# Splitting the row-of-scores load into a separate maximum load and a row load, and sharing the layer normalisation between the Scalar and GpSimd engines

A Trainium2 kernel in raw Bass, reviewed for correctness before it was run.

## The reference

~~~python
import numpy as np
import jax
import jax.numpy as jnp
def _softmax(x, axis=-1):
    return jax.nn.softmax(x, axis=axis)
def _gelu(x):
    return jax.nn.gelu(x, approximate=True)
def _silu(x):
    return jax.nn.silu(x)
def _sigmoid(x):
    return jax.nn.sigmoid(x)
def _layernorm(x, axis=-1, eps=1e-05):
    m = jnp.mean(x, axis=axis, keepdims=True)
    v = jnp.var(x, axis=axis, keepdims=True)
    return (x - m) / jnp.sqrt(v + eps)
def _scatter_add(tgt, idx, src, axis=0):
    return tgt.at[idx].add(src)
def _segment_sum(src, seg, n):
    return jax.ops.segment_sum(src, seg, n)
kernel_name = 'mk_adj_preln_d2_adj_r2_321b0d'
def setup_inputs(seed: int=0):
    np.random.seed(seed)
    _w = jnp.asarray
    def _rec_inputs():
        import jax
        import jax.numpy as jnp
        _gk = jax.random.key(seed)
        x = -0.0002928 + 1 * jax.random.normal(jax.random.fold_in(_gk, 1), (8, 1024, 128), jnp.float32)
        _a = jax.random.bernoulli(jax.random.fold_in(_gk, 2), 0.015625, (8, 1024, 1024))
        adj = _a.astype(jnp.int32)
        return (x, adj)
    x, adj = _rec_inputs()
    def _L0_gnn_setup():
        import jax, jax.numpy as jnp
        import numpy as np
        IN_F = 128
        OUT_F = 128
        ALPHA = 0.2
        def _xavier(key, shape, gain=1.414):
            fan_in, fan_out = (shape[0], shape[1])
            limit = gain * np.sqrt(6.0 / (fan_in + fan_out))
            return jax.random.uniform(key, shape, jnp.float32, -limit, limit)
        key = jax.random.key(seed)
        k1, k2, k3, k4 = jax.random.split(key, 4)
        B, N = (8, 1024)
        h = jax.random.normal(k1, (B, N, IN_F), jnp.float32)
        adj = jax.random.randint(k2, (B, N, N), 0, 2, jnp.int32)
        W = _xavier(k3, (IN_F, OUT_F))
        a = _xavier(k4, (2 * OUT_F, 1))
        return {'h': h, 'adj': adj, 'W': W, 'a': a}
    _L0_gnn_all = _L0_gnn_setup()
    _L0_gnn_in = {k: v for k, v in _L0_gnn_all.items() if k in ('W', 'a')}
    del _L0_gnn_all
    def _L1_gnn_setup():
        import jax, jax.numpy as jnp
        import numpy as np
        NEG_INF = -1000000000.0
        LEAKY_SLOPE = 0.2
        key = jax.random.key(seed)
        k1, k2, k3, k4 = jax.random.split(key, 4)
        B, N, D_in, D_out = (8, 1024, 128, 128)
        x = jax.random.normal(k1, (B, N, D_in), dtype=jnp.float32)
        adj_matrix = jax.random.randint(k2, (B, N, N), 0, 2, dtype=jnp.int32)
        W = jax.random.normal(k3, (D_out, D_in), dtype=jnp.float32) / np.sqrt(D_in)
        a = jax.random.normal(k4, (1, 2 * D_out), dtype=jnp.float32) / np.sqrt(2 * D_out)
        return {'x': x, 'adj_matrix': adj_matrix, 'W': W, 'a': a}
    _L1_gnn_all = _L1_gnn_setup()
    _L1_gnn_in = {k: v for k, v in _L1_gnn_all.items() if k in ('W', 'a')}
    del _L1_gnn_all
    return {'x': x, 'adj': adj, 'L0_gnn_W': _L0_gnn_in['W'], 'L0_gnn_a': _L0_gnn_in['a'], 'L1_gnn_W': _L1_gnn_in['W'], 'L1_gnn_a': _L1_gnn_in['a']}
def reference(x, adj, L0_gnn_W, L0_gnn_a, L1_gnn_W, L1_gnn_a):
    import jax
    import jax.numpy as jnp
    def _L0_gnn_ref(h, adj, W, a):
        import jax, jax.numpy as jnp
        import numpy as np
        IN_F = 128
        OUT_F = 128
        ALPHA = 0.2
        def _xavier(key, shape, gain=1.414):
            fan_in, fan_out = (shape[0], shape[1])
            limit = gain * np.sqrt(6.0 / (fan_in + fan_out))
            return jax.random.uniform(key, shape, jnp.float32, -limit, limit)
        Wh = jnp.einsum('bni,io->bno', h, W)
        a1 = a[:OUT_F, 0]
        a2 = a[OUT_F:, 0]
        e1 = Wh @ a1
        e2 = Wh @ a2
        e = e1[:, :, None] + e2[:, None, :]
        e = jnp.where(e > 0, e, ALPHA * e)
        neg = jnp.float32(-9000000000000000.0)
        scores = jnp.where(adj > 0, e, neg)
        attention = jax.nn.softmax(scores, axis=2)
        h_prime = jnp.einsum('bnm,bmo->bno', attention, Wh)
        return jax.nn.elu(h_prime)
    def _L1_gnn_ref(x, adj_matrix, W, a):
        import jax, jax.numpy as jnp
        import numpy as np
        NEG_INF = -1000000000.0
        LEAKY_SLOPE = 0.2
        h = jnp.einsum('bnd,od->bno', x, W)
        D = h.shape[-1]
        a_left, a_right = (a[0, :D], a[0, D:])
        e = (h @ a_left)[:, :, None] + (h @ a_right)[:, None, :]
        e = jnp.where(e > 0, e, LEAKY_SLOPE * e)
        e = jnp.where(adj_matrix == 0, NEG_INF, e)
        alpha = jax.nn.softmax(e, axis=-1)
        return jnp.einsum('bij,bjd->bid', alpha, h)
    h = jnp.maximum(_layernorm(x, axis=-1), 0.0)
    x = x + _L0_gnn_ref(h, adj, L0_gnn_W, L0_gnn_a)
    h = jnp.maximum(_layernorm(x, axis=-1), 0.0)
    x = x + _L1_gnn_ref(h, adj, L1_gnn_W, L1_gnn_a)
    return x
_drawn_inputs = setup_inputs
def setup_inputs(seed=0):
    import zlib
    import numpy as np
    out = dict(_drawn_inputs(seed))
    spreads = {}
    factors = {}
    for name, (base, spread) in spreads.items():
        noise = np.random.default_rng([zlib.crc32(name.encode()), seed]).standard_normal(out[name].shape)
        drawn = base * np.exp(spread * noise) if base else spread * noise
        out[name] = jnp.asarray(drawn.astype(out[name].dtype))
    for name, factor in factors.items():
        out[name] = (out[name] * factor).astype(out[name].dtype)
    return out
~~~

## The kernel before

This version passed the check below.

Parts that the change does not touch are left out, as marked.

~~~python
from contextlib import ExitStack
import concourse.bass as bass
from concourse import mybir
P = 128
F32 = mybir.dt.float32
I32 = mybir.dt.int32
ALU = mybir.AluOpType
ACT = mybir.ActivationFunctionType
AX_X = mybir.AxisListType.X
SLOPE = 0.2
EPS = 1e-5
EMPTY = 2.0 ** -112
Q_SCALE = 2.0 ** 80
def gat_two_layers(nc, x, adj, w0, w0t, a0, w1, w1t, a1, r_rows, out):
    B, T, _, N = adj.shape
    D = x.shape[2]
    C = D + 1
    E = D + 2
    BANK = 512
    NB = 3
    HALF = T // 2
    ADJ_SLOTS = 3
    LAST = 2 * B - 1
    LAST_SPLIT = T // 2
    WARM = (16, 4)
    EARLY_STATS = (1, 5, T)
    FIRST_PARTS = [(0, 1), (1, 2), (2, 4), (4, 6), (6, 8)]
    DRAIN = 2
    POOL_TILE = T
    bank_of = [(i // NB, i % NB) for i in range(T)]
    tiles_in = [NB, NB, T - 2 * NB]
    stages = [(l, b) for l in range(2) for b in range(B)]
    stage_of = {lb: n for n, lb in enumerate(stages)}
    SPREAD = (1,)
    last_parts = [(0, 3), (3, 5), (5, 6), (6, 7), (7, 8)]
    xv = x.rearrange("b (p t) d -> b p (t d)", t=T)
    ov = out.rearrange("b (p t) d -> b p (t d)", t=T)
    with ExitStack() as ctx:
        def sb(name, shape, dt=F32):
            return ctx.enter_context(nc.sbuf_tensor(name, shape, dt))
        def ps(name, shape):
            return ctx.enter_context(nc.psum_tensor(name, shape, F32))
        def sem(name):
            return ctx.enter_context(nc.semaphore(name))
# ... lines 45 to 64 left out
        q_rstd = sb("q_rstd", [P, T])
        xn = sb("xn", [P, T, D])
        hT = sb("hT", [P, T * P])
        hsums = sb("hsums", [P, 2, P])
        u_sums = sb("u_sums", [2, C])
        wh = sb("wh", [P, 2, T, C])
        ecol = sb("ecol", [P, T, 2])
        e_pair = sb("e_pair", [P, 2, T + 1])
        e_row = e_pair[:, 0, :]
        e2 = e_pair[:, 1, 0:T]
        emax = sb("emax", [P, 1])
        cmax = sb("cmax", [P, 1])
        zrow = sb("zrow", [P, T])
        from_max = sb("from_max", [P, T])
        sqr = sb("sqr", [P, 2, 3, T])
        row_r = sb("row_r", [P, 2, N])
        ROW = N + P
        in_row = sb("in_row", [P, ROW + 2 * C])
        row_parts = in_row[:, 0:ROW].rearrange("q (p t) -> q t p", t=T + 1)
        u_rows = in_row[:, ROW:ROW + 2 * C].rearrange("p (s c) -> p s c", s=2)
        uniform = sb("uniform", [P, 2, C])
        pbuf = sb("pbuf", [P, T, N])
        accs = sb("accs", [P, T, C])
        rec = sb("rec", [P, T])
        ex = sb("ex", [P, T, D])
        hp = accs[:, :, 0:D]
        acc = ps("acc", [P, NB, BANK])
        prj = ps("prj", [P, NB, BANK])
        tp = ps("tp", [P, 2 * BANK])
        HSUM0 = acc[:, NB - 1, 384:512]
        ROW0 = acc[:, 1, 0:P]
        WA = (prj[:, 0, 0:2], acc[:, 1, 0:2])
        UPAIR = tp[0:2, BANK:BANK + D]
        row_mem = nc.dram_tensor("row_mem", (ROW + 2 * C,), F32, kind="Internal").ap()
        TURNED = (tp[:, 0:2 * P], tp[:, BANK:BANK + 2 * P], acc[:, 1, 0:2 * P], acc[:, 2, 0:2 * P])
        USUM = prj[:, NB - 1, tiles_in[-1] * E:tiles_in[-1] * E + D]
        w_in = [sem(f"w_in{l}") for l in range(2)]
        x_half = sem("x_half")
        x_in = [sem(f"x_in{b}") for b in range(B)]
        adj_in = [[sem(f"adj_in{s}_{k}") for k in range(T // 2)] for s in range(ADJ_SLOTS)]
        out_stored = [sem(f"out_stored{b}") for b in range(B)]
        const_set = sem("const_set")
        sums_cleared = sem("sums_cleared")
        wa_done = [sem(f"wa_done{l}") for l in range(2)]
        wext_ready = [sem(f"wext_ready{l}") for l in range(2)]
        bn_half = sem("bn_half")
# ... lines 111 to 140 left out
        xn_ready = sem("xn_ready")
        tr_done = sem("tr_done")
        hT_ready = sem("hT_ready")
        prj_done = sem("prj_done")
        e_copied = sem("e_copied")
        wh_ready = sem("wh_ready")
        emax_ready = sem("emax_ready")
        emax_spread = sem("emax_spread")
        cmax_ready = sem("cmax_ready")
        z_ready = sem("z_ready")
        args_ready = sem("args_ready")
        sqr_ready = sem("sqr_ready")
        q_ready = sem("q_ready")
        row_added = sem("row_added")
        row_sorted = sem("row_sorted")
        r_written = sem("r_written")
        row_in = sem("row_in")
        p_ready = sem("p_ready")
        p_used = sem("p_used")
        acc_done = sem("acc_done")
        acc_copied = sem("acc_copied")
        rec_ready = sem("rec_ready")
        hp_ready = sem("hp_ready")
        hp_free = sem("hp_free")
        ex_ready = sem("ex_ready")
        elu_ready = sem("elu_ready")
        x1_ready = sem("x1_ready")
        seeded_last = sem("seeded_last")
        last_ready = sem("last_ready")
        def x_at(b):
            s = b * T * D
            return x_sb[:, s:s + T * D]
        def x3_at(b):
            return x_at(b).rearrange("p (t d) -> p t d", t=T)
        def adj_at(n, t):
            s = ((n % ADJ_SLOTS) * T + t) * N
            return adj_sb[:, s:s + N]
        def pool_round(m):
            return m if m < 2 else m - 1
        def spread_rows(m):
            return len([k for k in SPREAD if k < m])
        def loaded_rows(m):
            return len([k for k in range(1, m + 1) if k not in SPREAD])
        def e_copies(m):
            return 3 * m + 3 if m < 2 else 2 * m + 4
        def written(m):
            return loaded_rows(m) + (m - 1) // 2
        def hsum_of(n):
            return hsums[:, (n // 2) % 2, n % 2:n % 2 + 1]
        def uniform_of(e):
            return uniform[:, e, :] if e < 2 else u_rows[:, e % 2, :]
        def xn_before(m):
            return T * m - HALF
        block = ctx.enter_context(nc.Block())
        @block.sync
        def _(sp):
            def load_x(b):
                sp.dma_start(x_at(b), xv[b]).then_inc(x_in[b], 16)
            def load_adj(n, k):
                if n >= ADJ_SLOTS:
                    sp.wait_ge(p_ready, T * (n - ADJ_SLOTS) + 2 * k + 2)
                s = ((n % ADJ_SLOTS) * T + 2 * k) * N
                sp.dma_start(adj_sb[:, s:s + 2 * N].rearrange("p (t n) -> p t n", t=2),
                             adj[stages[n][1], 2 * k:2 * k + 2].rearrange("t p n -> p t n")
                             ).then_inc(adj_in[n % ADJ_SLOTS][k], 16)
            def load_row(m):
                k = loaded_rows(m)
                sp.wait_ge(emax_ready, m + 1)
                if k > 1:
                    sp.wait_ge(row_in, 16 * (k - 1))
                sp.dma_start(row_mem[0:ROW].rearrange("(p t) -> p t", t=T + 1),
                             e_row).then_inc(r_written, 16)
                if m % 2 == 1:
                    sp.wait_ge(u_copied, m // 2)
                    sp.dma_start(row_mem[ROW:ROW + 2 * C].rearrange("(s c) -> s c", s=2),
                                 u_sums[:, :]).then_inc(r_written, 16)
                sp.wait_ge(r_written, 16 * written(m))
                if k > 1:
                    sp.wait_ge(row_sorted, k - 1)
                sp.wait_ge(acc_copied, NB * (m - 1))
                if m % 2 == 0:
                    sp.dma_start(in_row[:, 0:ROW], row_mem[0:ROW].partition_broadcast(P)
                                 ).then_inc(row_in, 16)
                else:
                    sp.dma_start(in_row[:, :], row_mem.partition_broadcast(P)).then_inc(row_in, 16)
            def store(b):
                sp.wait_ge(hp_free, stage_of[1, b] + 1)
                sp.dma_start(ov[b], x_at(b)).then_inc(out_stored[b], 16)
            sp.dma_start(x_sb[:, 0:HALF * D], xv[0][:, 0:HALF * D]).then_inc(x_half, 16)
            sp.dma_start(w_tr[:, 0, :], w0t).then_inc(wa_in, 16)
            sp.dma_start(a_cols[:, 0, :], a0).then_inc(wa_in, 16)
            sp.dma_start(w_ext[:, 0, 0:D], w0).then_inc(w_in[0], 16)
            load_x(1)
            for k in range(2):
# ... lines 235 to 254 left out
            for k, (lo, hi) in enumerate(last_parts):
                sp.wait_ge(last_ready, k + 1)
                sp.dma_start(ov[B - 1][:, lo * D:hi * D],
                             x_at(B - 1)[:, lo * D:hi * D]).then_inc(out_stored[B - 1], 16)
            for b in range(B):
                sp.wait_ge(out_stored[b], 16 * (len(last_parts) if b == B - 1 else 1))
        @block.gpsimd
        def _(pool):
            def centre(m):
                pool.wait_ge(bn_done, m + 1)
                nc.gpsimd.tensor_tensor(mean2[:, :], stats[:, :, 1], stats[:, :, 4],
                                        ALU.add).then_inc(pool_halves, 1)
                pool.wait_ge(pool_halves, 3 * pool_round(m))
                nc.gpsimd.tensor_scalar(negmean[:, :], mean2[:, :], -0.5, None,
                                        ALU.mult).then_inc(pool_means, 1)
            def variance(m):
                k = pool_round(m)
                pool.wait_ge(bn_done, m + 1)
                nc.gpsimd.tensor_tensor(mdiff[:, :], stats[:, :, 1], stats[:, :, 4],
                                        ALU.subtract).then_inc(pool_halves, 1)
                nc.gpsimd.tensor_tensor(m2sum[:, :], stats[:, :, 2], stats[:, :, 5],
                                        ALU.add).then_inc(pool_halves, 1)
                pool.wait_ge(pool_halves, 3 * k + 2)
                nc.gpsimd.tensor_tensor(between[:, :], mdiff[:, :], mdiff[:, :],
                                        ALU.mult).then_inc(pool_means, 1)
                nc.gpsimd.tensor_scalar(m2sum[:, :], m2sum[:, :], D * EPS, 4.0 / D, ALU.add,
                                        ALU.mult).then_inc(pool_means, 1)
                pool.wait_ge(pool_means, 3 * k + 2)
                nc.gpsimd.tensor_tensor(vareps[:, :], m2sum[:, :], between[:, :],
                                        ALU.add).then_inc(vareps_ready, 1)
            def normaliser(m):
                pool.wait_ge(vareps_ready, m + 1)
                if m > 1:
                    pool.wait_ge(xn_ready, xn_before(m))
                nc.gpsimd.tensor_tensor(rstd[:, :], vareps[:, :], neg_half[:, :],
                                        ALU.pow).then_inc(rstd_ready, 1)
                pool.wait_ge(rstd_ready, m)
                nc.gpsimd.tensor_tensor(shift[:, :], negmean[:, :], rstd[:, :],
                                        ALU.mult).then_inc(shift_ready, 1)
            def scale_wh_pool(m):
                pool.wait_ge(q_known, m + 1)
                nc.gpsimd.tensor_scalar(wh[:, m % 2, :, D], sqr[:, m % 2, 1, :], Q_SCALE, None,
                                        ALU.mult).then_inc(q_ready, 1)
                pool.wait_ge(q_ready, m + 1)
                for t in range(POOL_TILE, T):
                    k, s = bank_of[t]
                    nc.gpsimd.tensor_scalar(wh[:, m % 2, t, 0:D], prj[:, k, s * E:s * E + D],
                                            wh[:, m % 2, t, D:C], None,
                                            ALU.mult).then_inc(wh_ready, 1)
            nc.gpsimd.memset(ident[:, :], 0.0).then_inc(const_set, 1)
            pool.wait_ge(const_set, 1)
            nc.gpsimd.affine_select(out=ident[:, :], in_=ident[:, :],
                                    compare_op=ALU.not_equal, fill=1.0, base=0,
                                    pattern=[[-1, P]], channel_multiplier=1).then_inc(const_set, 1)
            nc.gpsimd.memset(neg_half[:, :], -0.5).then_inc(const_set, 1)
            nc.gpsimd.memset(uniform[:, :, D:C], EMPTY * N).then_inc(const_set, 1)
            nc.gpsimd.memset(u_sums[:, D:C], EMPTY * N).then_inc(const_set, 1)
            nc.gpsimd.memset(hsums[:, :, :], 0.0).then_inc(sums_cleared, 1)
            pool.wait_ge(const_set, 5)
            variance(0)
            pool.wait_ge(std0_ready, 1)
            pool.wait_ge(xn_ready, HALF)
            pool.wait_ge(xn_dve, HALF)
            for m in range(1, LAST + 1):
                if m != 2:
                    centre(m)
                    variance(m)
                normaliser(m)
                if m > 2:
                    scale_wh_pool(m - 1)
            scale_wh_pool(LAST)
        @block.scalar
        def _(act):
            def centre_first():
                act.wait_ge(mean0_ready, 1)
                src = x3_at(0)
                for t in range(HALF):
                    nc.scalar.activation(xn[:, t, :], src[:, t, :], ACT.Relu,
                                         bias=negmean[:, t:t + 1]).then_inc(xn_ready, 1)
            def copy_wa(l):
                act.wait_ge(wa_done[l], 1)
                nc.scalar.activation(w_ext[:, l, D:E], WA[l], ACT.Copy).then_inc(wext_ready[l], 1)
            def copy_hT_first(k):
# ... lines 338 to 358 left out
            def scale_wh_first(tiles):
# ... lines 360 to 362 left out
                for t in tiles:
                    k, s = bank_of[t]
                    nc.scalar.activation(wh[:, 0, t, 0:D], prj[:, k, s * E:s * E + D], ACT.Copy,
                                         scale=q_rstd[:, t:t + 1]).then_inc(wh_ready, 1)
            def normalise(m, tiles=range(T)):
                if tiles[0] == 0:
                    act.wait_ge(tr_done, m)
                    act.wait_ge(shift_ready, m)
                    nc.scalar.activation(act_gate[:, :], shift[:, 0:1], ACT.Copy)
                src = x3_at(stages[m][1])
                for t in tiles:
                    nc.scalar.activation(xn[:, t, :], src[:, t, :], ACT.Identity,
                                         bias=shift[:, t:t + 1],
                                         scale=rstd[:, t:t + 1]).then_inc(xn_ready, 1)
            def copy_hT(m):
                act.wait_ge(tr_done, m + 1)
                if m // 2 == 2:
                    act.wait_ge(prj_done, 2)
# ... lines 381 to 384 left out
            def exps(m):
# ... lines 386 to 393 left out
                if m > 0:
                    act.wait_ge(q_known, m + 1)
                    nc.scalar.mul(wh[:, m % 2, :, D], sqr[:, m % 2, 1, :],
                                  Q_SCALE).then_inc(q_ready, 1)
            def exps_later(m):
                act.wait_ge(args_ready, m + 1)
                nc.scalar.activation(sqr[:, m % 2, 1, :], from_max[:, :], ACT.Exp,
                                     scale=SLOPE).then_inc(q_known, 1)
                nc.scalar.activation(sqr[:, m % 2, 0, :], from_max[:, :], ACT.Exp,
                                     scale=1.0 - SLOPE).then_inc(sqr_ready, 1)
            def scale_wh(m, tiles=range(T)):
                act.wait_ge(q_ready, m + 1)
                for t in tiles:
                    k, s = bank_of[t]
                    nc.scalar.activation(wh[:, m % 2, t, 0:D], prj[:, k, s * E:s * E + D],
                                         ACT.Copy,
                                         scale=wh[:, m % 2, t, D:C]).then_inc(wh_ready, 1)
            def copy_row(m):
                k = spread_rows(m)
                for h in range(2):
                    act.wait_ge(row_spread, 2 * k + h + 1)
                    cols = slice(h * (N // 2), (h + 1) * (N // 2))
                    nc.scalar.activation(row_r[:, m % 2, cols], tp[:, cols],
                                         ACT.Copy).then_inc(row_copied, 1)
            def make_row(m):
                k = loaded_rows(m)
                act.wait_ge(row_in, 16 * k)
                act.wait_ge(cmax_ready, m + 1)
                act.wait_ge(p_ready, T * (m - 1))
                nc.scalar.activation(row_r[:, m % 2, :].rearrange("q (t p) -> q t p", t=T),
                                     row_parts[:, 0:T, :], ACT.Relu,
                                     bias=cmax[:, 0:1]).then_inc(row_added, 1)
                act.wait_ge(row_added, k)
                nc.scalar.activation(row_r[:, m % 2, :], row_r[:, m % 2, :], ACT.Exp,
                                     scale=SLOPE - 1.0).then_inc(row_sorted, 1)
            def scale_accs(e):
                act.wait_ge(rec_ready, e + 1)
                for t in range(T):
                    op = nc.scalar.activation(hp[:, t, :], hp[:, t, :], ACT.Copy,
                                              scale=rec[:, t:t + 1])
                op.then_inc(hp_ready, 1)
            def elu_exp(e):
                l, b = stages[e]
                act.wait_ge(hp_ready, e + 1)
                if b > 0:
# ... lines 439 to 443 left out
            def seed_last():
                act.wait_ge(wh_ready, T * LAST + T)
                act.wait_ge(e_copied, e_copies(LAST))
                act.wait_ge(row_in, 16 * loaded_rows(LAST))
                for k in range(len(last_parts) - NB):
                    nc.scalar.activation(prj[:, k, 0:C], uniform_of(LAST), ACT.Copy).then_inc(seeded_last, 1)
            half = slice(HALF * D, T * D)
            nc.scalar.dma_start(x_sb[:, half], xv[0][:, half]).then_inc(x_in[0], 16)
# ... lines 452 to 477 left out
            copy_row(1)
            scale_wh(1)
            copy_hT(2)
            for n in range(1, LAST + 1):
                elu = stages[n - 1][0] == 0
                if n == LAST:
                    seed_last()
                scale_accs(n - 1)
                if n < LAST:
                    if elu:
                        elu_exp(n - 1)
                    if n + 2 <= LAST:
                        normalise(n + 2)
                    exps_later(n + 1)
                    make_row(n + 1)
                    scale_wh(n + 1, range(POOL_TILE))
                if n + 2 <= LAST:
                    copy_hT(n + 2)
        @block.vector
        def _(dve):
            def means_first(lo, hi, k):
                nc.vector.tensor_tensor(mean2[:, lo:hi], stats[:, lo:hi, 1], stats[:, lo:hi, 4],
                                        ALU.add).then_inc(mean0_sum, 1)
                dve.wait_ge(mean0_sum, k + 1)
                nc.vector.tensor_scalar(negmean[:, lo:hi], mean2[:, lo:hi], -0.5, None,
                                        ALU.mult).then_inc(mean0_ready, 1)
            def statistics_first():
                src = x3_at(0)
                dve.wait_ge(x_half, 16)
                nc.vector.memset(gate[:, :], 0.0)
                for t in range(HALF):
                    st = nc.vector.bn_stats(stats[:, t, :], src[:, t, :])
                st.then_inc(bn_half, 1)
                dve.wait_ge(bn_half, 1)
# ... lines 512 to 520 left out
                for t in range(HALF, T):
                    nc.vector.tensor_scalar(xn[:, t, :], src[:, t, :], negmean[:, t:t + 1], 0.0,
                                            ALU.add, ALU.max).then_inc(xn_dve, 1)
            def statistics_second(tiles):
                src = x3_at(1)
# ... lines 526 to 545 left out
            def moments(m):
                dve.wait_ge(bn_done, m + 1)
                dve.wait_ge(shift_ready, m - 1)
                nc.vector.tensor_tensor(mdiff[:, :], stats[:, :, 1], stats[:, :, 4],
                                        ALU.subtract).then_inc(halves_done, 1)
                nc.vector.scalar_tensor_tensor(m2sum[:, :], stats[:, :, 2], D * EPS, stats[:, :, 5],
                                               ALU.add, ALU.add).then_inc(halves_done, 1)
                nc.vector.tensor_tensor(mean2[:, :], stats[:, :, 1], stats[:, :, 4],
                                        ALU.add).then_inc(halves_done, 1)
                dve.wait_ge(halves_done, 3)
                nc.vector.tensor_tensor(between[:, :], mdiff[:, :], mdiff[:, :],
                                        ALU.mult).then_inc(mean_ready, 1)
                nc.vector.tensor_scalar(negmean[:, :], mean2[:, :], -0.5, None,
                                        ALU.mult).then_inc(mean_ready, 1)
                dve.wait_ge(mean_ready, 2)
                nc.vector.scalar_tensor_tensor(vareps[:, :], m2sum[:, :], 4.0 / D, between[:, :],
                                               ALU.mult, ALU.add).then_inc(vareps_ready, 1)
            def copy_e_first():
                dve.wait_ge(prj_done, 1)
                dve.wait_ge(rstd0_ready, 1)
                for lo, hi, k0, k1 in ((0, 2 * NB, 0, 2), (2 * NB, T, 2, NB)):
# ... lines 567 to 569 left out
                    nc.vector.tensor_tensor(
                        ecol[:, lo:hi, :].rearrange("p (b s) e -> p b s e", b=k1 - k0), raw,
                        by.unsqueeze(3).to_broadcast([P, k1 - k0, w, 2]),
                        ALU.mult).then_inc(e_copied, 1)
                dve.wait_ge(e_copied, 2)
                nc.vector.tensor_reduce(emax[:, :], ecol[:, :, 1], AX_X, ALU.max).then_inc(emax_ready, 1)
            def uniform_first():
                dve.wait_ge(usum_done, 1)
                nc.vector.tensor_scalar(uniform[:, 0, 0:D], USUM, EMPTY, None,
                                        ALU.mult).then_inc(e_copied, 1)
            def copy_e(m):
                dve.wait_ge(prj_done, m + 1)
# ... lines 582 to 586 left out
                nc.vector.tensor_scalar(uniform[:, m, 0:D], USUM, EMPTY, None,
                                        ALU.mult).then_inc(e_copied, 1)
                dve.wait_ge(e_copied, e_copies(m))
                nc.vector.tensor_reduce(emax[:, :], ecol[:, :, 1], AX_X, ALU.max).then_inc(emax_ready, 1)
            def copy_e_later(m):
                dve.wait_ge(prj_done, m + 1)
# ... lines 593 to 599 left out
                nc.vector.tensor_reduce(e_row[:, T:T + 1], e2, AX_X,
                                        ALU.max).then_inc(emax_ready, 1)
            def copy_u(n):
                k = n // 2
                dve.wait_ge(upair_done, k)
                if k > 1:
                    dve.wait_ge(r_written, 16 * written(n - 1))
                nc.vector.tensor_scalar(u_sums[:, 0:D], UPAIR, EMPTY, None,
                                        ALU.mult).then_inc(u_copied, 1)
            def exp_args_first():
                dve.wait_ge(emax_spread, 1)
                nc.vector.tensor_reduce(cmax[:, :], tp[:, 0:P], AX_X, ALU.max).then_inc(cmax_ready, 1)
                dve.wait_ge(cmax_ready, 1)
                nc.vector.tensor_scalar(zrow[:, :], ecol[:, :, 0], cmax[:, 0:1], 0.0, ALU.add,
                                        ALU.max).then_inc(z_ready, 1)
                nc.vector.tensor_scalar(from_max[:, :], ecol[:, :, 1], cmax[:, 0:1], None,
                                        ALU.subtract).then_inc(args_ready, 1)
            def exp_args(m):
                dve.wait_ge(emax_spread, m + 1)
                nc.vector.tensor_reduce(cmax[:, :], tp[:, 0:P], AX_X, ALU.max).then_inc(cmax_ready, 1)
                dve.wait_ge(cmax_ready, m + 1)
                nc.vector.tensor_scalar(zrow[:, :], ecol[:, :, 0], cmax[:, 0:1], 0.0, ALU.add,
                                        ALU.max).then_inc(z_ready, 1)
                nc.vector.tensor_scalar(from_max[:, :], ecol[:, :, 1], cmax[:, 0:1], None,
                                        ALU.subtract).then_inc(args_ready, 1)
            def exp_args_later(m):
                dve.wait_ge(row_in, 16 * loaded_rows(m))
                nc.vector.tensor_reduce(cmax[:, :], row_parts[:, T, :], AX_X,
                                        ALU.max).then_inc(cmax_ready, 1)
                dve.wait_ge(cmax_ready, m + 1)
                nc.vector.tensor_scalar(from_max[:, :], e2, cmax[:, 0:1], None,
                                        ALU.subtract).then_inc(args_ready, 1)
            def masks_first():
                dve.wait_ge(adj_in[0][0], 16)
                dve.wait_ge(sqr_ready, 1)
                for q, (lo, hi) in enumerate(FIRST_PARTS):
                    cols = slice(lo * P, hi * P)
                    if lo in (0, 1, HALF):
                        dve.wait_ge(r_spread, (0, 1, HALF).index(lo) + 1)
                    nc.vector.scalar_tensor_tensor(
                        pbuf[:, 0, cols], ROW0 if lo == 0 else tp[:, cols], sqr[:, 0, 0, 0:1], adj_at(0, 0)[:, cols],
                        ALU.max, ALU.min).then_inc(p_part if hi < T else p_ready, 1)
                for h in range(2):
                    cols = slice(h * (N // 2), (h + 1) * (N // 2))
                    dve.wait_ge(row0_ready, h + 1)
                    nc.vector.scalar_tensor_tensor(
                        pbuf[:, 1, cols], row_r[:, 0, cols], sqr[:, 0, 0, 1:2],
                        adj_at(0, 1)[:, cols],
                        ALU.max, ALU.min).then_inc(p_part if h == 0 else p_ready, 1)
            def masks(n, tiles):
                for t in tiles:
                    dve.wait_ge(adj_in[n % ADJ_SLOTS][t // 2], 16 * (n // ADJ_SLOTS + 1))
                    if n == 0:
                        dve.wait_ge(row0_ready, 2)
                    elif t == 0:
# ... lines 655 to 657 left out
                        else:
                            dve.wait_ge(row_sorted, loaded_rows(n))
                    nc.vector.scalar_tensor_tensor(pbuf[:, t, :], row_r[:, n % 2, :],
                                                   sqr[:, n % 2, 0, t:t + 1], adj_at(n, t),
                                                   ALU.max, ALU.min).then_inc(p_ready, 1)
            def copy_acc(e, k):
                if k == 0 and e > 0:
                    dve.wait_ge(hp_free, e)
                if k == 0 and e > 1:
                    dve.wait_ge(row_in, 16 * loaded_rows(e + 1 - e % 2))
                dve.wait_ge(acc_done, NB * e + k + 1)
                w = tiles_in[k]
                nc.vector.tensor_tensor(
                    accs[:, k * NB:k * NB + w, :],
                    acc[:, k, 0:w * C].rearrange("p (s c) -> p s c", c=C),
                    uniform_of(e).unsqueeze(1).to_broadcast([P, w, C]),
                    ALU.add).then_inc(acc_copied, 1)
            def take_acc(e):
                for k in range(NB):
# ... lines 677 to 684 left out
            def add_x(b):
                e = stage_of[0, b]
                dve.wait_ge(hp_free, e + 1)
                nc.vector.tensor_tensor(x3_at(b), x3_at(b), ex[:, :, :],
                                        ALU.add).then_inc(x1_ready, 1)
            def add_hp(b):
                e = stage_of[1, b]
                dve.wait_ge(hp_ready, e + 1)
                nc.vector.tensor_tensor(x3_at(b), hp, x3_at(b), ALU.add).then_inc(hp_free, 1)
            def last():
                x_out = x3_at(B - 1)
                for k, (lo, hi) in enumerate(last_parts):
                    dve.wait_ge(acc_done, NB * LAST + k + 1)
                    w = hi - lo
                    if k < NB:
                        nc.vector.tensor_tensor(
                            accs[:, lo:hi, :],
                            acc[:, k, 0:w * C].rearrange("p (s c) -> p s c", c=C),
                            uniform_of(LAST).unsqueeze(1).to_broadcast([P, w, C]),
                            ALU.add).then_inc(acc_copied, 1)
                        dve.wait_ge(acc_copied, NB * LAST + k + 1)
                        sums, den = accs[:, lo:hi, 0:D], accs[:, lo:hi, D]
# ... lines 707 to 717 left out
            statistics_second(range(EARLY_STATS[0]))
            dve.wait_ge(tr_done, 1)
            nc.vector.tensor_copy(hT[:, 6 * P:T * P], TURNED[3]).then_inc(hT_dve, 1)
            dve.wait_ge(std0_ready, 1)
# ... lines 722 to 727 left out
            nc.vector.scalar_tensor_tensor(q_rstd[:, :], sqr[:, 0, 1, :], Q_SCALE, rstd0[:, :],
                                           ALU.mult, ALU.mult).then_inc(q_rstd_ready, 1)
            nc.vector.tensor_scalar(wh[:, 0, :, D], sqr[:, 0, 1, :], Q_SCALE, None,
                                    ALU.mult).then_inc(q_ready, 1)
            masks_first()
            masks(0, (2,))
# ... lines 734 to 736 left out
            moments(2)
            masks(0, (4, 5))
            copy_e(1)
            masks(0, (6,))
            exp_args(1)
            masks(0, (7,))
            statistics(3)
            for n in range(1, LAST):
                l, b = stages[n - 1]
                masks(n, range(DRAIN))
                take_acc(n - 1)
                copy_e_later(n + 1)
                if n % 2 == 0:
                    copy_u(n)
                masks(n, range(DRAIN, 6))
                if l == 0:
                    add_elu(b)
                    masks(n, (6,))
                    add_x(b)
                    exp_args_later(n + 1)
                    masks(n, (7,))
                else:
                    add_hp(b)
                    masks(n, (6,))
                    exp_args_later(n + 1)
                    masks(n, (7,))
                if n + 3 <= LAST:
                    statistics(n + 3)
            masks(LAST, range(DRAIN))
            take_acc(LAST - 1)
            masks(LAST, range(DRAIN, 5))
            add_hp(B - 2)
            masks(LAST, (5, 6, 7))
            last()
        @block.tensor
        def _(pe):
            def keep_warm(count):
                for _ in range(count):
# ... lines 775 to 782 left out
            def turn(t):
                return nc.tensor.transpose(tp[:, t * P:(t + 1) * P], xn[:, t, :], ident[:, :])
            def turn_pair(k):
                for t in (2 * k, 2 * k + 1):
                    if t < HALF:
                        pe.wait_ge(xn_ready, t + 1)
                    else:
                        pe.wait_ge(xn_dve, t - HALF + 1)
                    mm = nc.tensor.transpose(TURNED[k][:, (t % 2) * P:(t % 2 + 1) * P], xn[:, t, :],
                                             ident[:, :])
                mm.then_inc(tr_pair if k < 3 else tr_done, 1)
            def transposes(m):
                if m == 1:
                    pe.wait_ge(p_ready, 1)
                    pe.wait_ge(row0_ready, 2)
                elif m - 1 in SPREAD:
                    pe.wait_ge(row_copied, 2 * spread_rows(m))
                pe.wait_ge(xn_ready, xn_before(m + 1))
                if m > 3:
                    pe.wait_ge(u_copied, (m - 2) // 2)
                for t in range(T):
                    mm = turn(t)
                mm.then_inc(tr_done, 1)
            def project_first(tiles):
                if tiles[0] == 0:
                    pe.wait_ge(w_in[0], 16)
                    pe.wait_ge(wext_ready[0], 1)
                for t in tiles:
                    k, s = bank_of[t]
                    if t < HALF:
                        pe.wait_ge(hT_pair, t // 2 + 1)
# ... lines 814 to 835 left out
            def project(m):
                l = stages[m][0]
                pe.wait_ge(hT_ready, m + 1)
                pe.wait_ge(wh_ready, T * m)
                if m == 1:
                    pe.wait_ge(e_copied, 3)
# ... lines 842 to 857 left out
            def spread_emax(m):
                pe.wait_ge(emax_ready, m + 1)
                nc.tensor.transpose(tp[:, 0:P], emax[:, 0:1].to_broadcast([P, P]),
                                    ident[:, :]).then_inc(emax_spread, 1)
# ... lines 862 to 887 left out
            def attend(n, tiles):
                for t in tiles:
                    if n == 0:
                        pe.wait_ge(q_ready, 1)
                        pe.wait_ge(wh_ready, t + 1)
                    elif t == 0:
                        pe.wait_ge(wh_ready, T * n + T)
                    in_parts = n == 0 and t < 2
                    if not in_parts:
# ... lines 897 to 970 left out
def kernel(x, adj, L0_gnn_W, L0_gnn_a, L1_gnn_W, L1_gnn_a):
# ... lines 972 to 986 left out
    for name, a in ins.items():
        a = np.ascontiguousarray(a)
        arrays[f"in_{name}"] = a
        aps.append(nc.dram_tensor(f"in_{name}", a.shape, mybir.dt.from_np(a.dtype),
                                  kind="ExternalInput").ap())
    r_rows = nc.dram_tensor("r_rows", (t, P), F32, kind="Internal").ap()
    res = nc.dram_tensor("out_x", x.shape, F32, kind="ExternalOutput").ap()
# ... lines 994 to 997 left out
~~~

## The change

The change shortens the path from the projected attention scores to the exponentials of a stage. The per-partition maxima travel through their own small DRAM buffer `emax_mem` and arrive in `in_emax`, so `exp_args_later` can run before the full row lands and earlier in the Vector engine's loop. GpSimd takes tiles `POOL_TILE` to `T` of the normalisation through `normalise_pool`, counted by `xn_pool`. The Scalar engine scales the first half of `wh` before it builds the row.

~~~diff
--- before.py
+++ after.py
@@ -25,9 +25,9 @@
     WARM = (16, 4)
     EARLY_STATS = (1, 5, T)
     FIRST_PARTS = [(0, 1), (1, 2), (2, 4), (4, 6), (6, 8)]
     DRAIN = 2
-    POOL_TILE = T
+    POOL_TILE = 5
     bank_of = [(i // NB, i % NB) for i in range(T)]
     tiles_in = [NB, NB, T - 2 * NB]
     stages = [(l, b) for l in range(2) for b in range(B)]
     stage_of = {lb: n for n, lb in enumerate(stages)}
@@ -77,12 +77,12 @@
         zrow = sb("zrow", [P, T])
         from_max = sb("from_max", [P, T])
         sqr = sb("sqr", [P, 2, 3, T])
         row_r = sb("row_r", [P, 2, N])
-        ROW = N + P
-        in_row = sb("in_row", [P, ROW + 2 * C])
-        row_parts = in_row[:, 0:ROW].rearrange("q (p t) -> q t p", t=T + 1)
-        u_rows = in_row[:, ROW:ROW + 2 * C].rearrange("p (s c) -> p s c", s=2)
+        in_emax = sb("in_emax", [P, P])
+        in_row = sb("in_row", [P, N + 2 * C])
+        row_by_node = in_row[:, 0:N]
+        u_rows = in_row[:, N:N + 2 * C].rearrange("p (s c) -> p s c", s=2)
         uniform = sb("uniform", [P, 2, C])
         pbuf = sb("pbuf", [P, T, N])
         accs = sb("accs", [P, T, C])
         rec = sb("rec", [P, T])
@@ -94,9 +94,10 @@
         HSUM0 = acc[:, NB - 1, 384:512]
         ROW0 = acc[:, 1, 0:P]
         WA = (prj[:, 0, 0:2], acc[:, 1, 0:2])
         UPAIR = tp[0:2, BANK:BANK + D]
-        row_mem = nc.dram_tensor("row_mem", (ROW + 2 * C,), F32, kind="Internal").ap()
+        emax_mem = nc.dram_tensor("emax_mem", (P, 1), F32, kind="Internal").ap()
+        row_mem = nc.dram_tensor("row_mem", (N + 2 * C,), F32, kind="Internal").ap()
         TURNED = (tp[:, 0:2 * P], tp[:, BANK:BANK + 2 * P], acc[:, 1, 0:2 * P], acc[:, 2, 0:2 * P])
         USUM = prj[:, NB - 1, tiles_in[-1] * E:tiles_in[-1] * E + D]
         w_in = [sem(f"w_in{l}") for l in range(2)]
         x_half = sem("x_half")
@@ -154,8 +155,11 @@
         row_added = sem("row_added")
         row_sorted = sem("row_sorted")
         r_written = sem("r_written")
         row_in = sem("row_in")
+        emax_written = sem("emax_written")
+        emax_in = sem("emax_in")
+        xn_pool = sem("xn_pool")
         p_ready = sem("p_ready")
         p_used = sem("p_used")
         acc_done = sem("acc_done")
         acc_copied = sem("acc_copied")
@@ -189,9 +193,9 @@
             return hsums[:, (n // 2) % 2, n % 2:n % 2 + 1]
         def uniform_of(e):
             return uniform[:, e, :] if e < 2 else u_rows[:, e % 2, :]
         def xn_before(m):
-            return T * m - HALF
+            return T * min(m, 3) - HALF + POOL_TILE * max(m - 3, 0)
         block = ctx.enter_context(nc.Block())
         @block.sync
         def _(sp):
             def load_x(b):
@@ -204,23 +208,28 @@
                              adj[stages[n][1], 2 * k:2 * k + 2].rearrange("t p n -> p t n")
                              ).then_inc(adj_in[n % ADJ_SLOTS][k], 16)
             def load_row(m):
                 k = loaded_rows(m)
-                sp.wait_ge(emax_ready, m + 1)
                 if k > 1:
+                    sp.wait_ge(emax_in, 16 * (k - 1))
                     sp.wait_ge(row_in, 16 * (k - 1))
-                sp.dma_start(row_mem[0:ROW].rearrange("(p t) -> p t", t=T + 1),
-                             e_row).then_inc(r_written, 16)
+                sp.dma_start(emax_mem[:, :], e_row[:, T:T + 1]).then_inc(emax_written, 16)
+                sp.dma_start(row_mem[0:N].rearrange("(p t) -> p t", t=T),
+                             e_row[:, 0:T]).then_inc(r_written, 16)
                 if m % 2 == 1:
                     sp.wait_ge(u_copied, m // 2)
-                    sp.dma_start(row_mem[ROW:ROW + 2 * C].rearrange("(s c) -> s c", s=2),
+                    sp.dma_start(row_mem[N:N + 2 * C].rearrange("(s c) -> s c", s=2),
                                  u_sums[:, :]).then_inc(r_written, 16)
+                sp.wait_ge(emax_written, 16 * k)
+                sp.wait_ge(cmax_ready, m)
+                sp.dma_start(in_emax[:, :], emax_mem.rearrange("p o -> (p o)").partition_broadcast(P)
+                             ).then_inc(emax_in, 16)
                 sp.wait_ge(r_written, 16 * written(m))
                 if k > 1:
                     sp.wait_ge(row_sorted, k - 1)
                 sp.wait_ge(acc_copied, NB * (m - 1))
                 if m % 2 == 0:
-                    sp.dma_start(in_row[:, 0:ROW], row_mem[0:ROW].partition_broadcast(P)
+                    sp.dma_start(row_by_node, row_mem[0:N].partition_broadcast(P)
                                  ).then_inc(row_in, 16)
                 else:
                     sp.dma_start(in_row[:, :], row_mem.partition_broadcast(P)).then_inc(row_in, 16)
             def store(b):
@@ -290,18 +299,20 @@
                                         ALU.pow).then_inc(rstd_ready, 1)
                 pool.wait_ge(rstd_ready, m)
                 nc.gpsimd.tensor_tensor(shift[:, :], negmean[:, :], rstd[:, :],
                                         ALU.mult).then_inc(shift_ready, 1)
-            def scale_wh_pool(m):
+            def normalise_pool(m):
+                pool.wait_ge(shift_ready, m)
+                pool.wait_ge(tr_done, m)
+                src = x3_at(stages[m][1])
+                for t in range(POOL_TILE, T):
+                    nc.gpsimd.tensor_scalar(xn[:, t, :], src[:, t, :], rstd[:, t:t + 1],
+                                            shift[:, t:t + 1], ALU.mult,
+                                            ALU.add).then_inc(xn_pool, 1)
+            def last_column(m):
                 pool.wait_ge(q_known, m + 1)
                 nc.gpsimd.tensor_scalar(wh[:, m % 2, :, D], sqr[:, m % 2, 1, :], Q_SCALE, None,
                                         ALU.mult).then_inc(q_ready, 1)
-                pool.wait_ge(q_ready, m + 1)
-                for t in range(POOL_TILE, T):
-                    k, s = bank_of[t]
-                    nc.gpsimd.tensor_scalar(wh[:, m % 2, t, 0:D], prj[:, k, s * E:s * E + D],
-                                            wh[:, m % 2, t, D:C], None,
-                                            ALU.mult).then_inc(wh_ready, 1)
             nc.gpsimd.memset(ident[:, :], 0.0).then_inc(const_set, 1)
             pool.wait_ge(const_set, 1)
             nc.gpsimd.affine_select(out=ident[:, :], in_=ident[:, :],
                                     compare_op=ALU.not_equal, fill=1.0, base=0,
@@ -320,10 +331,11 @@
                     centre(m)
                     variance(m)
                 normaliser(m)
                 if m > 2:
-                    scale_wh_pool(m - 1)
-            scale_wh_pool(LAST)
+                    normalise_pool(m)
+                    last_column(m - 1)
+            last_column(LAST)
         @block.scalar
         def _(act):
             def centre_first():
                 act.wait_ge(mean0_ready, 1)
@@ -420,9 +432,10 @@
                 act.wait_ge(row_in, 16 * k)
                 act.wait_ge(cmax_ready, m + 1)
                 act.wait_ge(p_ready, T * (m - 1))
                 nc.scalar.activation(row_r[:, m % 2, :].rearrange("q (t p) -> q t p", t=T),
-                                     row_parts[:, 0:T, :], ACT.Relu,
+                                     row_by_node[:, :].rearrange("q (p t) -> q t p", t=T),
+                                     ACT.Relu,
                                      bias=cmax[:, 0:1]).then_inc(row_added, 1)
                 act.wait_ge(row_added, k)
                 nc.scalar.activation(row_r[:, m % 2, :], row_r[:, m % 2, :], ACT.Exp,
                                      scale=SLOPE - 1.0).then_inc(row_sorted, 1)
@@ -488,10 +501,11 @@
                         elu_exp(n - 1)
                     if n + 2 <= LAST:
                         normalise(n + 2)
                     exps_later(n + 1)
+                    scale_wh(n + 1, range(T // 2))
                     make_row(n + 1)
-                    scale_wh(n + 1, range(POOL_TILE))
+                    scale_wh(n + 1, range(T // 2, T))
                 if n + 2 <= LAST:
                     copy_hT(n + 2)
         @block.vector
         def _(dve):
@@ -622,10 +636,10 @@
                                         ALU.max).then_inc(z_ready, 1)
                 nc.vector.tensor_scalar(from_max[:, :], ecol[:, :, 1], cmax[:, 0:1], None,
                                         ALU.subtract).then_inc(args_ready, 1)
             def exp_args_later(m):
-                dve.wait_ge(row_in, 16 * loaded_rows(m))
-                nc.vector.tensor_reduce(cmax[:, :], row_parts[:, T, :], AX_X,
+                dve.wait_ge(emax_in, 16 * loaded_rows(m))
+                nc.vector.tensor_reduce(cmax[:, :], in_emax[:, :], AX_X,
                                         ALU.max).then_inc(cmax_ready, 1)
                 dve.wait_ge(cmax_ready, m + 1)
                 nc.vector.tensor_scalar(from_max[:, :], e2, cmax[:, 0:1], None,
                                         ALU.subtract).then_inc(args_ready, 1)
@@ -750,17 +764,16 @@
                     copy_u(n)
                 masks(n, range(DRAIN, 6))
                 if l == 0:
                     add_elu(b)
+                    exp_args_later(n + 1)
                     masks(n, (6,))
                     add_x(b)
-                    exp_args_later(n + 1)
                     masks(n, (7,))
                 else:
                     add_hp(b)
-                    masks(n, (6,))
                     exp_args_later(n + 1)
-                    masks(n, (7,))
+                    masks(n, (6, 7))
                 if n + 3 <= LAST:
                     statistics(n + 3)
             masks(LAST, range(DRAIN))
             take_acc(LAST - 1)
@@ -791,8 +804,10 @@
                     mm = nc.tensor.transpose(TURNED[k][:, (t % 2) * P:(t % 2 + 1) * P], xn[:, t, :],
                                              ident[:, :])
                 mm.then_inc(tr_pair if k < 3 else tr_done, 1)
             def transposes(m):
+                if m > 2:
+                    pe.wait_ge(xn_pool, (T - POOL_TILE) * (m - 2))
                 if m == 1:
                     pe.wait_ge(p_ready, 1)
                     pe.wait_ge(row0_ready, 2)
                 elif m - 1 in SPREAD:
~~~

## The check

The check is the build for the chip, then a run in the instruction-level simulator with its race detector on. The run must end, and the outputs must be finite and agree with the reference within bounds. The ways it can end:

A. it passes
B. a data race: two accesses to the same memory (SBUF, PSUM or DRAM) that nothing orders, a PSUM bank conflict among them
C. a semaphore race: a wait that different increments can meet, or an increment or clear that is not ordered with a wait and can change what the wait sees
D. deadlock or hang: instructions wait on each other for ever, whether the build finds the cycle, the simulator stops, or the run times out
E. NaN or inf turns up in an output or on the way
F. wrong values: finite, but they differ from the reference by more than the check allows
G. a read of memory that was never written or still holds another tile's data, or an access out of bounds
H. the build refuses the kernel: no space, an operand or instruction that the hardware rules do not allow, or a check of the builder such as low-precision accumulation
I. the chip stops the program with an error

## The review, before the run

**`xn`, tiles 5 to 7 (least trust).** `normalise_pool(m)` writes `xn[:, t, :]` for `t in range(POOL_TILE, T)`, which is tiles 5, 6 and 7, for every m > 2. The Scalar engine should then write only tiles 0 to 4. Its definition is still `def normalise(m, tiles=range(T))`, and the loop still calls `normalise(n + 2)` without tiles, so it writes all eight.

At m = 3 the Scalar side waits for `tr_done` ≥ 3 and `shift_ready` ≥ 3. GpSimd waits for the same two values. Neither waits for the other, so two engines write the same SBUF bytes unordered.

**`xn_ready` counts.** `xn_before` now assumes five increments per stage from m = 3 on.
- The Scalar engine gives 4 + 8 + 8 = 20 increments through m = 2, then eight per stage.
- `transposes(3)` waits for `xn_before(4)` = 24 − 4 + 5 = 25. That is met after tile 4 of stage 3, while the Scalar engine may still be writing tiles 5 to 7. The `xn_pool` ≥ 3 wait covers only GpSimd's copy.
- `transposes(4)` waits for 30. Stage 3 already ends at 28, so 30 means two tiles of stage 4. The PE can read tiles 2 to 4 before they are written.
- `normaliser(4)` waits for 25 before it overwrites `rstd` and then `shift`; here `last_column(2)` has already waited for `q_known` ≥ 3, which follows the Scalar engine's reads of both for stage 3.

The waits err low, so this gives races and no hang.

**`e_row` into `emax_mem` and `row_mem`.** The old `load_row` opened with `sp.wait_ge(emax_ready, m + 1)`, which ordered the DMA after `copy_e_later(m)` on the Vector engine. The change deletes it.
- For m = 2, k = 1, so no wait inside the function precedes the two DMAs that read `e_row`.
- For later m, the `emax_in` and `row_in` waits cover only the previous row.
- The caller is not shown. A preceding `load_adj` wait on `p_ready` might order some trips, but there are no adjacency loads for stages past `LAST` to cover the last rows.

This is a second probable race. On the first trip it could also read never-written bytes.

**`in_emax`.** `sp.wait_ge(cmax_ready, m)` puts the new load after `exp_args_later(m - 1)` has read the old contents. The reader waits `emax_in` ≥ 16·`loaded_rows(m)`. Safe.

**`emax_mem`, `row_mem`.** Rewrites wait for the previous `emax_in` and `row_in`. Each broadcast waits for `emax_written` or `r_written`. Safe.

**`e_row` rewritten by `copy_e_later(m)`.** From m = 3 on, `masks(m - 1, …)` at tile 0 waits `row_sorted`. That implies `row_in`, and so the end of the earlier `r_written` DMA. Safe.

**`cmax`.** `exp_args_later(n + 1)` no longer waits `row_in`, but for n ≥ 2 `masks(n, …)` has already waited for `make_row(n)` through `row_sorted`. Safe.

**`wh`, `sqr`.** `last_column(m)` and `scale_wh(m)` follow `q_known`. That follows `exp_args_later(m)`, which comes after `take_acc(m - 2)`. `wh_ready` still receives 4 + 4 = 8 per stage. Safe.

**Deadlock.** `scale_wh(n + 1, range(T // 2))` needs `q_ready` from GpSimd's iteration n + 2. That needs `tr_done` ≥ n + 2, which the Scalar engine already awaited in `normalise(n + 2)`. At the moved `exp_args_later(n + 1)`, `p_ready` stands at 8n + 6, enough for a preceding `load_adj(n + 3, 2)`. No cycle found.

**Build and layout.** GpSimd no longer has any code that touches PSUM. `in_emax` plus the shorter `in_row` uses the same space as before. `row_by_node` split as `(p t)` matches the order in which `row_mem` is written. The maths of the two normalisation forms agrees: multiply by `rstd`, add `shift`.

The double write is unordered whatever the timing, so a race detector should name it, or the `e_row` read, before any comparison of values.

Chances: A 2%, B 83%, C 1%, D 2%, E 4%, F 3%, G 4%, H 1%, I 0%.

Forecast: B

## The result

The version failed with a data race.

~~~text
RaceCondition: Single-core race (core 0)
WRITE(e_pair) without proper synchronization with prior op READ(e_pair) that updates r_written to 16, but this WRITE only waited on r_written >= 0. The prior op is SDMA packets on HWDGE queue of SP (qSPDynamicHW) engines 0,1,2,3,4,5,6,7,8,9,10,11,12,13,14,15 (#18 on engine 0).
Prior Instruction I-70 :  SP DMACopy out=[dt.float32@row_mem_set:[[8, 128], [1, 8]]] in=[dt.float32@e_pair_set:[[18, 128], [1, 8]]] queue=qSPDynamicHW mode=Copy oob_is_err=True cce_op=AluOpType.bypass single_packet=False ant_dge_precooked=True  update:S[r_written]+=16
Current Instruction I-1607 : DVE TensorCopy wait:S[prj_done]>=3 out=[dt.float32@e_pair_set:[[18, 128], [1, 6], [9, 2]]] in=[dt.float32@prj_set+128:[[1536, 128], [512, 2], [130, 3], [1, 2]]]  update:S[e_copied]++1
~~~

## The repair

A later version passed the same check. Against the failing version:

~~~diff
--- before.py
+++ after.py
@@ -203,18 +203,19 @@
             def load_adj(n, k):
                 if n >= ADJ_SLOTS:
                     sp.wait_ge(p_ready, T * (n - ADJ_SLOTS) + 2 * k + 2)
                 s = ((n % ADJ_SLOTS) * T + 2 * k) * N
                 sp.dma_start(adj_sb[:, s:s + 2 * N].rearrange("p (t n) -> p t n", t=2),
                              adj[stages[n][1], 2 * k:2 * k + 2].rearrange("t p n -> p t n")
                              ).then_inc(adj_in[n % ADJ_SLOTS][k], 16)
             def load_row(m):
                 k = loaded_rows(m)
+                sp.wait_ge(emax_ready, m + 1)
                 if k > 1:
                     sp.wait_ge(emax_in, 16 * (k - 1))
                     sp.wait_ge(row_in, 16 * (k - 1))
                 sp.dma_start(emax_mem[:, :], e_row[:, T:T + 1]).then_inc(emax_written, 16)
                 sp.dma_start(row_mem[0:N].rearrange("(p t) -> p t", t=T),
                              e_row[:, 0:T]).then_inc(r_written, 16)
                 if m % 2 == 1:
                     sp.wait_ge(u_copied, m // 2)
                     sp.dma_start(row_mem[N:N + 2 * C].rearrange("(s c) -> s c", s=2),
@@ -494,19 +495,19 @@
             for n in range(1, LAST + 1):
                 elu = stages[n - 1][0] == 0
                 if n == LAST:
                     seed_last()
                 scale_accs(n - 1)
                 if n < LAST:
                     if elu:
                         elu_exp(n - 1)
                     if n + 2 <= LAST:
-                        normalise(n + 2)
+                        normalise(n + 2, range(POOL_TILE))
                     exps_later(n + 1)
                     scale_wh(n + 1, range(T // 2))
                     make_row(n + 1)
                     scale_wh(n + 1, range(T // 2, T))
                 if n + 2 <= LAST:
                     copy_hT(n + 2)
         @block.vector
         def _(dve):
             def means_first(lo, hi, k):
~~~

## Which parts matter

Each of these was run through the same check:

- only the part of the repair at lines 212 to 212 (from `if k > 1:`) of the failing version: failed with a data race ("RaceCondition: Single-core race (core 0) / WRITE(xn) without proper synchronization with prior op WRITE(xn) which is Pool instruction #37, but this WRITE is only synchronized with Pool instructions through #36. / Prior Instruction I-453 :  PL TensorScalarPtr wait:S[tr_done]>=3 out=[dt.float32@xn_set+640:[[1024, 128], [1, 128]]] in=[dt.float32@x_sb_set+3712:[[8192, 128], [1, 128]], dt.float32@rstd_set+5:[[8, 128], [1, 1]], dt.float32@shift_set+5:[[8, 128], [1, 1]]] op0=AluOpType.mult reverse0=False op1=AluOpType.add reverse1=False apply_transpose=False is")
- only the part of the repair at lines 503 to 503 (from `normalise(n + 2)`) of the failing version: failed with a data race, as before

## Why

The change deletes the first wait of `load_row(m)`, `sp.wait_ge(emax_ready, m + 1)`. That wait was what held the SP queue until `copy_e_later(m)` on the Vector engine had filled `e_row` and its last column.

The message can be tied to a trip.
- The DMA raises `r_written` to 16, so it is the first row write.
- `SPREAD = (1,)` makes stage 2 the first loaded row: `loaded_rows(2)` is 1 and `written(2)` is 1 + 0 = 1. The DMA therefore belongs to `load_row(2)`.
- Its output, `[[8, 128], [1, 8]]`, is the eight columns written to `row_mem[0:N]`.
- The Vector copy waits for `prj_done` ≥ 3, which is `m + 1` for `copy_e_later(2)`, called with n = 1 in the Vector loop.
- That copy writes columns 0 to 5 and 9 to 14 of `e_pair`. Columns 0 to 5 overlap the DMA's 0 to 7.

With k = 1 the two waits under `if k > 1:` are skipped. Inside `load_row(2)`, nothing then precedes the two DMAs that read `e_row`. The run found the DMA's read first and the Vector write after it, with nothing between them: "only waited on r_written >= 0".

The checker reports this as a write after an unfinished read. The intended order is the opposite: the DMA must read after the write. A wait on `r_written` before the Vector copy would answer the message's wording and still send the wrong bytes. The `emax_mem` DMA reads column 8, which this copy does not touch. It has the same missing order against the `tensor_reduce` into `e_row[:, T:T+1]`, though no run names it.

The first repair line restores the wait. `load_row(2)` now waits for `emax_ready` ≥ 3, which the reduce that ends `copy_e_later(2)` supplies. This is a cure, because it restores the producer-to-consumer order for both DMAs.

Run alone, that line moves the failure to `xn`. The Pool instruction named there waits for `tr_done` ≥ 3, so it is `normalise_pool(3)`. Its offset 640 is 5·128, tile 5, and its source 3712 is 3·1024 + 640, batch 3, tile 5. The other writer is cut off in the printed message. By the code it is `normalise(n + 2)` on the Scalar engine, which still takes its default `range(T)` and so writes tiles 5 to 7 as well. Both sides wait for the same `tr_done` and `shift_ready`, and neither waits for the other.

`normalise(n + 2, range(POOL_TILE))` gives tiles 0 to 4 to Scalar and 5 to 7 to GpSimd. It also makes the counts true. `xn_before` adds five per stage from stage 3 on, while the failing code incremented `xn_ready` eight times. With five, `transposes(3)` at 25 and `transposes(4)` at 30 wait for whole Scalar shares.

Run alone, the normalisation line left the first race in place. Both lines are therefore needed, and together they pass.

The repair leaves the split buffers, `last_column`, the split `scale_wh` and the earlier `exp_args_later` as they were, so neither race needed a change to them.

The evidence does not settle what bytes the early DMA read. Nothing printed writes `e_row` before `copy_e_later(2)`, but some lines are left out and the run stopped at the race. Nor does any run show whether the low `xn` counts would have produced a separate report.

## On a chip

It could do harm on a chip. The Trainium skill's architecture overview says that engines run in parallel, that only semaphores order them, and that unsynchronised access to the same memory is a real hazard, so the DMA could broadcast scores and maxima that the Vector engine had not yet written. By the code, the `xn` fault could also let the PE transpose tiles too early, because `xn_ready` ran ahead of `xn_before`; no chip run is shown.

## The review in hindsight

The forecast was right, and the review named both faults that the repair removes. The step that matched the tool's first message was "For m = 2, k = 1, so no wait inside the function precedes the two DMAs that read `e_row`." It came from reading a deleted line as a lost order and asking which waits remained on the first trip.

The double write of `xn` tiles 5 to 7 and the five-against-eight count were also right. The run with only the wait restored reported tile 5 at stage 3.

The order of trust differed from the order of the reports: `xn` was ranked first and `e_row` called "a second probable race". Both are real races. The stage numbers alone do not settle which is reported first, since `copy_e_later(2)` and `normalise(3)` both run in trip n = 1 of their engines' loops. The ranking did not affect the letter.

## What to carry to other kernels

When a buffer's transfer is split or moved earlier, list every wait that the old code placed before the first read of the source, and check that each still stands on the first trip, where waits under `if k > 1:` do nothing. When part of a loop moves to another engine, check that the call on the old engine really gives up those tiles and that its increments match the new wait formula. A race report of a write after a read may mean that the read came too early, so settle which order the data needs before adding a wait. Expect the checker to stop at the first race: here the second showed only after the first was repaired.
